# A change to a kernel

A Trainium2 kernel in raw Bass. Each change is traced through the code before it is run; then its result is given, and at the end why.

## The inputs

From the reference program:

~~~python
kernel_name = 'mk_sandwich_d1_jaxref_r4_cb061b'
_drawn_inputs = setup_inputs
def setup_inputs(seed: int=0):
    np.random.seed(seed)
    _w = jnp.asarray
    def _L0_attn_setup():
        import jax, jax.numpy as jnp
        import numpy as np
        import math
        DIM = 256
        HEADS = 16
        HEAD_DIM = DIM // HEADS
        B, N = (1, 1024)
        key = jax.random.key(seed)
        k1, k2, k3, k4 = jax.random.split(key, 4)
        content = jax.random.normal(k1, (B, N, DIM), dtype=jnp.float32)
        Wq = jnp.eye(DIM, dtype=jnp.float32) + 0.02 * jax.random.normal(k2, (DIM, DIM), dtype=jnp.float32)
        Wk = jnp.eye(DIM, dtype=jnp.float32) + 0.02 * jax.random.normal(k3, (DIM, DIM), dtype=jnp.float32)
        Wv = jnp.eye(DIM, dtype=jnp.float32) + 0.02 * jax.random.normal(k4, (DIM, DIM), dtype=jnp.float32)
        return {'content': content, 'Wq': Wq, 'Wk': Wk, 'Wv': Wv}
    _L0_attn_in = _L0_attn_setup()
    def _L0_ffn_setup():
        import jax, jax.numpy as jnp
        import numpy as np
        B, S, D = (4, 512, 256)
        E, K = (8, 2)
        DFF = 4 * D
        key = jax.random.key(seed)
        k1, k2, k3, k4 = jax.random.split(key, 4)
        x = jax.random.normal(k1, (B, S, D), dtype=jnp.float32)
        router_w = jax.random.normal(k2, (D, E), dtype=jnp.float32) * (1.0 / np.sqrt(D))
        w_fc = jax.random.normal(k3, (E, D, DFF), dtype=jnp.float32) * (1.0 / np.sqrt(D))
        w_proj = jax.random.normal(k4, (E, DFF, D), dtype=jnp.float32) * (1.0 / np.sqrt(DFF))
        return {'x': x, 'router_w': router_w, 'w_fc': w_fc, 'w_proj': w_proj}
    _L0_ffn_in = _L0_ffn_setup()
    _d = {'L0_attn_content': _L0_attn_in['content'], 'L0_attn_Wq': _L0_attn_in['Wq'], 'L0_attn_Wk': _L0_attn_in['Wk'], 'L0_attn_Wv': _L0_attn_in['Wv'], 'L0_ffn_router_w': _L0_ffn_in['router_w'], 'L0_ffn_w_fc': _L0_ffn_in['w_fc'], 'L0_ffn_w_proj': _L0_ffn_in['w_proj']}
    _x0 = _d['L0_attn_content']
    _d['L0_attn_content'] = jax.random.normal(jax.random.fold_in(jax.random.key(seed), 1), (4, 1024, 256), dtype=_x0.dtype)
    del _x0
    return _d
def setup_inputs(seed=0):
    import zlib
    import numpy as np
    out = dict(_drawn_inputs(seed))
    spreads = {}
    factors = {}
    for name, (base, spread) in spreads.items():
        noise = np.random.default_rng([zlib.crc32(name.encode()), seed]).standard_normal(out[name].shape)
        drawn = base * np.exp(spread * noise) if base else spread * noise
        out[name] = jnp.asarray(drawn.astype(out[name].dtype))
    for name, factor in factors.items():
        out[name] = (out[name] * factor).astype(out[name].dtype)
    return out
~~~

## The kernel

This version passes the check below. Parts that the changes do not touch are left out, as marked.

~~~python
import concourse.bass as bass
from concourse import mybir
from contextlib import ExitStack
def sandwich(nc, x_d, wq_d, wk_d, wv_d, router_d, wfc_d, wproj_d, out_d):
    F32, BF16, I32, U32 = mybir.dt.float32, mybir.dt.bfloat16, mybir.dt.int32, mybir.dt.uint32
    ACT = mybir.ActivationFunctionType
    ALU = mybir.AluOpType
    AX = mybir.AxisListType
    ds = bass.ds
    P = 128
    NB, N, D = x_d.shape
    H, DH = 16, D // 16
    KC = D // P
    QT = N // P
    NH = NB * H
    TT = NB * QT
    E, _, FF = wfc_d.shape
    FC = FF // P
    TOPK = 2
    NT = TT * TOPK + E - 1
    NTOK = NB * N
    CT = 512
    TPC = CT // P
# ... lines 24 to 27 left out
    EPS = 1e-5
    WSTEP = KC * FF
    assert WSTEP == FC * D and CPB == 2 and N == 1024
    qk_d = nc.dram_tensor("qk_parts", [2, 3, NB * D, N], BF16, kind="Internal").ap()
    DG = D + 2
    x2_d = nc.dram_tensor("expert_in", [NTOK + P, DG], F32, kind="Internal").ap()
# ... lines 34 to 36 left out
    x2_t = x2_d[0:NTOK, :].rearrange("(t p) d -> p t d", p=P)
    ys_t = ys_d.rearrange("(t p) d -> p t d", p=P)
    ctx = ExitStack()
    with ctx:
        def sb(name, shape, dt=F32):
            return ctx.enter_context(nc.sbuf_tensor(name, shape, dt))
        def sem(name):
            return ctx.enter_context(nc.semaphore(name))
        wfc = sb("wfc", [P, E * WSTEP])
        arena = sb("arena", [P, E * WSTEP])
        yx = sb("yx", [P, TT, D])
        x1 = sb("x1", [P, TT, D])
        KB = 256
        GH = 4
        NSL = 3
        VW = DH + 1
        GQK = GH * 2 * KB
        v_sb = arena[:, 0:NH * QT * DH]
        a0 = NH * QT * DH
        slots = [arena[:, a0:a0 + 2 * GQK], arena[:, a0 + 2 * GQK:a0 + 4 * GQK], wfc[:, 6 * WSTEP:8 * WSTEP]]
        assert a0 + 4 * GQK <= E * WSTEP and 2 * GQK == 2 * WSTEP
# ... lines 58 to 70 stand in the diff
                 for s in range(NET)]
        w0 += NET * GH * 512
        md_sb = [wfc[:, w0 + s * GH * P:w0 + (s + 1) * GH * P].rearrange("p (h q) -> p h q", h=GH) for s in range(NET)]
# ... lines 74 to 95 left out
        ident = sb("ident", [P, P])
        stats = sb("stats", [P, 2, TPC, 6])
        mv = sb("mv", [P, 2, TPC, 2])
        std = sb("std", [P, 2, TPC])
        rstd = sb("rstd", [P, 2, TPC])
        mhalf = sb("mhalf", [P, TPC])
# ... lines 102 to 113 left out
        pause = sb("pause", [P, 1])
# ... lines 115 to 118 left out
        TE = TPC * E
        lg = rt[:, 0:TE].rearrange("p (t e) -> p t e", e=E)
        top = rt[:, TE:TE + TPC * 8].rearrange("p (t e) -> p t e", e=8)
        topi = rt[:, 2 * TE:2 * TE + TPC * 8].bitcast(U32).rearrange("p (t e) -> p t e", e=8)
        slot_j = rt[:, 4 * TE:6 * TE].rearrange("p (j t e) -> p j t e", j=TOPK, e=E)
        choice = rt[:, 6 * TE:6 * TE + TPC * TOPK].rearrange("p (t j) -> p t j", j=TOPK)
        oh = rt[:, 512:512 + TOPK * TT * E].rearrange("p (j t e) -> p j t e", j=TOPK, e=E)
        oh_bf = sb("oh_bf", [P, TT, E], BF16)
        gate = sb("gate", [P, TT, 2])
# ... lines 128 to 140 left out
        lof = sb("lof", [P, TOPK, TT])
# ... lines 142 to 155 left out
        x2T = sb("x2T", [P, KC, CT])
# ... lines 157 to 174 left out
        shift = sb("shift", [P, TT])
        ps = ctx.enter_context(nc.psum_tensor("ps", [P, 8, 512], F32))
        def bk(i):
            return ps[:, i, :]
        s_w = sem("s_w")
        s_ident = sem("s_ident")
        s_const = sem("s_const")
# ... lines 182 to 200 left out
        s_max = sem("s_max")
# ... lines 202 to 207 left out
        s_ST = sem("s_ST")
        s_expB = sem("s_expB")
# ... lines 210 to 215 left out
        s_norm = sem("s_norm")
        s_zero = sem("s_zero")
        s_xin = sem("s_xin")
        s_wp = sem("s_wp")
        s_bny = sem("s_bny")
        s_vary = sem("s_vary")
        s_rsy = sem("s_rsy")
        s_bnx = sem("s_bnx")
        s_varx = sem("s_varx")
        s_rsx = sem("s_rsx")
        s_shift = sem("s_shift")
        s_add = sem("s_add")
        s_x2 = sem("s_x2")
        s_x2t = sem("s_x2t")
        s_x2e = sem("s_x2e")
        s_lg = sem("s_lg")
        s_r = sem("s_r")
        s_d2 = sem("s_d2")
        s_ex2 = sem("s_ex2")
        s_oh = sem("s_oh")
        s_rank = sem("s_rank")
        s_rt = sem("s_rt")
# ... lines 238 to 244 stand in the diff
        s_inv = sem("s_inv")
        s_tok = sem("s_tok")
        s_gs = sem("s_gs")
        s_gt = sem("s_gt")
        s_gw = sem("s_gw")
        s_ysz = sem("s_ysz")
        s_gate = sem("s_gate")
        s_tab = sem("s_tab")
        s_xs = [sem("s_xs0"), sem("s_xs1")]
# ... lines 254 to 274 left out
        U = GH * QT
        NGR = NH // GH
        MROW = 96
        MR = 3 * QT
        assert SROWS == MROW and N == 1024 and NGR == 16 and QT == 8
        HQ = QT // 2
        HALVES = (1, 0)
        BURSTS = tuple((i, 1) for i in range(QT)) + tuple((i, 0) for i in range(HQ))
        NBU = len(BURSTS)
        NCH = (NBU + HQ) * GH
# ... lines 285 to 306 left out
        at_norm = [x + 2 for x in at_turn]
# ... lines 308 to 316 left out
        at_parts = [QT * hl + QT for hl in range(GH)]
        at_ex = [QT * hl + LAG_E for hl in range(GH)]
        AT_VH = U - 2
# ... lines 320 to 326 stand in the diff
        begins = [min(b for b in range(NBU) if BURSTS[b][1] == hf) for hf in HALVES]
        pv0 = [at_piece[NPC * b] for b in begins]
# ... lines 329 to 331 left out
        for hl, x in enumerate(at_m):
            j = M_HALF[hl]
# ... lines 334 to 355 stand in the diff
        def wait_pos(eng, s, v):
            if isinstance(v, int) and v <= 0:
# ... lines 358 to 368 stand in the diff
            for cc in range(CPB):
                step(0, cc, NB > 1 or cc + 1 < CPB)
# ... lines 371 to 378 left out
        def _(sp):
# ... lines 380 to 429 left out
            with sp.Fori(0, (NGR - 1 - NSL) // NSL) as r:
                for u in range(NSL):
                    sp.wait_ge(s_ST, NCH * (NSL * r + (u + 1)))
                    load_group(NSL * r + (NSL + u), u)
            sp.wait_ge(s_ST, NCH * (NGR - NSL))
            load_group(NGR - 1, (NGR - 1) % NSL)
            def load_wproj(e):
# ... lines 437 to 466 stand in the diff
            for q in range(TT // TPC):
                sp.dma_start(yv[:, q * TPC:(q + 1) * TPC, :], ys_t[:, q * TPC:(q + 1) * TPC, :]).then_inc(s_yl[q], 16)
            sp.wait_ge(s_out, 16 * TT // TPC)
        @block.gpsimd
        def _(pool):
            pool.memset(ident[:, :], 0.0).then_inc(s_const, 1)
# ... lines 473 to 521 left out
            def split(b, cc):
                for g in range(4):
                    n = 4 * (CPB * b + cc) + g
                    pool.wait_ge(s_p2, n + 1)
                    pool.tensor_tensor(parts[g][:, 2, :], resid[g % 2], parts[g][:, 1, :],
                                       ALU.subtract).then_inc(s_p3, 1)
            with pool.Fori(0, NB) as b:
# ... lines 529 to 543 stand in the diff
                        if not live(p, back):
# ... lines 545 to 547 left out
                        pool.wait_ge(s_max, QT * h + QT)
# ... lines 549 to 574 left out
                    for b, back in due(at_mask, k):
# ... lines 576 to 578 left out
                        pool.wait_ge(s_expB, NCH * g + (chunk_of(b, GH - 1) + 1))
                        wait_pos(pool, s_pv, NBU * g + b - NET + 1)
                        q = upper(b) - P
# ... lines 582 to 592 stand in the diff
                pool.indirect_dma_start(out=xslot[t % 2], out_offset=None, in_=x2_d,
                                        in_offset=bass.IndirectOffsetOnAxis(ap=tok[:, t:t + 1], axis=0))\
                    .then_inc(s_xs[t % 2], 16)
            def scatter(t):
# ... lines 597 to 599 left out
                pool.indirect_dma_start(out=ys_d, in_=yslot[t % 2], in_offset=None,
# ... lines 601 to 607 stand in the diff
            for t in range(3):
                gather(t)
            for t in range(NT):
# ... lines 611 to 619 left out
        def _(act):
# ... lines 621 to 629 left out
            def project(b, cc, nxt):
# ... lines 631 to 639 left out
                for j in range(2):
                    act.wait_ge(s_v, 2 * c + j + 1)
                    for t in range(2):
                        i = TPC * cc + 2 * j + t
                        dst = v_sb.rearrange("p (b h i d) -> p b h i d", b=NB, h=H, i=QT)[:, ds(b, 1), :, i, :]
# ... lines 645 to 648 left out
            copy_xn(0, 0)
# ... lines 650 to 669 stand in the diff
                        h = GH * (p - back) + hl
                        act.wait_ge(s_mtp, h + 1)
                        wait_pos(act, s_ex, h)
                        nc.scalar.copy(mT[MROW:MROW + MR, :],
                                       bk(6 + HALVES[M_HALF[hl]])[MROW:MROW + MR, 0:P]).then_inc(s_mtc, 1)
                    for c, back in due(at_chunk, k):
                        if not live(p, back):
                            continue
                        g = p - back
                        act.wait_ge(s_ST, NCH * g + c + 1)
                        if is_corner(c):
# ... lines 681 to 699 stand in the diff
                                     scale=pcol[:, 0:1]).then_inc(s_hip, 1)
# ... lines 701 to 715 left out
            def root_y(q):
                act.wait_ge(s_var3, q + 1)
                nc.scalar.activation(std[:, q % 2, :], mv[:, q % 2, :, 1], ACT.Sqrt).then_inc(s_std3, 1)
# ... lines 719 to 729 left out
        def _(pe):
# ... lines 731 to 765 left out
            def chunk(p, u, c, back):
# ... lines 767 to 783 stand in the diff
                for n, back in due(at_piece, k):
# ... lines 785 to 798 left out
                    for n, (kind, q0, q1) in enumerate(segments(b, piece)):
                        if kind == "d":
                            pe.wait_ge(s_mask, NDG * g + sum(diagonal(x) for x in range(b + 1)))
                        for hl in range(GH):
                            rows, lhs, rhs = {
                                "v": (VW, vh[v][:, hl, i, :], et[:, hl, q0:q1]),
                                "n": (VW, vone[:, :], et[:, hl, q0:q1]),
                                "d": (DH, vh[v][:, hl, i, 0:DH], md_sb[b % NET][:, hl, :])}[kind]
                            ins = nc.tensor.matmul(out[32 * hl:32 * hl + rows, q0:q1], lhs, rhs,
# ... lines 808 to 837 stand in the diff
                                           start=False, stop=(t == TT - 1), skip_group_check=True)
                ins.then_inc(s_rank, 1)
            def body(p, u):
# ... lines 841 to 848 stand in the diff
                        if not live(p, back):
# ... lines 850 to 882 left out
            pe.wait_ge(s_const, NCONST)
# ... lines 884 to 904 stand in the diff
                ins.then_inc(s_inv, 1)
            pe.wait_ge(s_tab, 1)
            pe.wait_ge(s_wfc, 16 * E * KC)
            def transpose_x(t, s):
                pe.wait_ge(s_xs[s], 16 * (t // 2 + 1) if isinstance(t, int) else t * 8 + 8 * (2 - s))
# ... lines 910 to 964 left out
        def _(dve):
# ... lines 966 to 974 left out
            def ln_apply(dst, src, s, n, s_chain, chain1):
                nc.vector.reciprocal(rstd[:, s, 0:n], std[:, s, 0:n]).then_inc(s_chain, 1)
                dve.wait_ge(s_chain, chain1)
                for t in range(n):
                    ins = nc.vector.tensor_scalar(dst[t], src[t], mv[:, s, t, 0:1], rstd[:, s, t:t + 1],
# ... lines 980 to 999 stand in the diff
            def apply_c(n, s):
                rows = [xc[s][:, t, :] for t in range(TPC)]
                dve.wait_ge(s_std, n + 1)
                ln_apply(rows, rows, s, TPC, s_bn, CH * (n + 1)).then_inc(s_xn, 1)
# ... lines 1004 to 1025 left out
            apply_c(0, 0)
            copy_xn(0, 0)
# ... lines 1028 to 1040 stand in the diff
                    ins = nc.vector.max(top[:, t, :], lg[:, t, :])
                ins.then_inc(s_rt, 1)
                dve.wait_ge(s_rt, n + 2)
                nc.vector.memset(pause[:, :], 0.0)
                for t in range(TPC):
                    ins = nc.vector.max_index(topi[:, t, :], top[:, t, :], lg[:, t, :])
                ins.then_inc(s_rt, 1)
                nc.vector.tensor_tensor(gtmp[:, tiles], top[:, :, 1], top[:, :, 0], ALU.subtract).then_inc(s_d2, 1)
                dve.wait_ge(s_rt, n + 3)
                nc.vector.tensor_copy(choice, topi[:, :, 0:TOPK]).then_inc(s_rt, 1)
                dve.wait_ge(s_rt, n + 4)
                for j in range(TOPK):
                    ins = nc.vector.tensor_tensor(oh[:, j, tiles, :],
                                                  choice[:, :, j].unsqueeze(2).to_broadcast([P, TPC, E]),
# ... lines 1055 to 1067 stand in the diff
                    ins = nc.vector.tensor_reduce(posf[:, j, tiles], slot_j[:, j], AX.X, ALU.add)
# ... lines 1069 to 1145 stand in the diff
                        if k % QT == 0:
# ... lines 1147 to 1152 stand in the diff
                        g, hf = p - back, HALVES[j]
                        dve.wait_ge(s_pv, NBU * g + (ends[j] + 1))
                        wait_pos(dve, s_T4, 2 * (g - 1) + (j + 1))
                        nc.vector.tensor_copy(po_sb[:, hf * 512:(hf + 1) * 512], bk(6 + hf)).then_inc(s_poc, 1)
                    for j, back in due(at_norm, k):
                        if not live(p, back):
                            continue
                        g, v, hf = p - back, (u - back) % NSL, HALVES[j]
                        o4 = bk(6 + hf).rearrange("p (i h r) -> p i h r", i=HQ, h=GH)
                        sl = slice(HQ * hf, HQ * hf + HQ)
                        dve.wait_ge(s_T4, 2 * g + (j + 1))
                        if hf == 0:
                            dve.wait_ge(s_expB, NCH * (g + 1))
                            nc.vector.tensor_tensor(den_t[:, :, :], o4[:, :, :, DH],
                                                    den_u[:, v].rearrange("p h i -> p i h"), ALU.add).then_inc(s_dt, 1)
                            dve.wait_ge(s_dt, g + 1)
                        nc.vector.reciprocal(rden[:, sl, :], den_t[:, :, :] if hf == 0 else o4[:, :, :, DH])\
                          .then_inc(s_rc, 1)
                        dve.wait_ge(s_rc, 2 * g + (j + 1))
                        hh, bb = (GH * g) % H, (GH * g) // H
                        dst = yx[:, ds(bb * QT + HQ * hf, HQ), ds(hh * DH, GH * DH)]
# ... lines 1174 to 1184 stand in the diff
                ins.then_inc(s_r, 1)
                dve.wait_ge(s_r, n_r[0])
            dve.wait_ge(s_rank, G)
# ... lines 1188 to 1320 left out
~~~

## The check

Each version is built for the chip and then run in the instruction-level simulator with its race detector on. The run must end, and the outputs must be finite and agree with the reference within bounds. A version can fail by a data race, a semaphore race, a deadlock, NaN or inf, wrong values, a read of memory that it has not written, or a refusal by the build. The simulator fills memory that was never written with NaN and refuses most reads of bytes that still belong to an earlier tile. The race detector takes semaphore waits and drains, with what follows from them, as order. Queue order serves between TensorE's matmuls and transposes, except in the row-tile case below; on another engine it does not order a compute instruction's write after an earlier compute instruction's read, whatever the distance. It also counts as data races, when nothing orders them, two engines on one PSUM bank and 32-partition quadrant, reads included; two matmuls from different row tiles of one tiling mode into one bank and quadrant; and two Pool instructions in which different Q7 cores both read or both write the same 16 partitions, the cores being counted from each operand's start partition. A wait on an engine's compute instruction covers its earlier compute instructions. Most reads of SBUF or PSUM bytes last written under another tensor's name are refused, padding included.

## Change 1, to the kernel above

~~~diff
--- before.py
+++ after.py
@@ -58,13 +58,13 @@
         qs = [sl[:, 0:GQK].bitcast(BF16).rearrange("p (h n) -> p h n", h=GH) for sl in slots]
         ks = [sl[:, GQK:2 * GQK].bitcast(BF16).rearrange("p (h n) -> p h n", h=GH) for sl in slots]
         NPR = TOPK * TT
-        lo1 = arena[:, 6 * WSTEP:8 * WSTEP].bitcast(BF16).rearrange("p (j t l) -> p j t l", j=TOPK, l=P)
-        lo1_n = arena[:, 6 * WSTEP:8 * WSTEP].bitcast(BF16).rearrange("p (n l) -> p n l", l=P)
+        lo1 = yx[:, :, :].rearrange("p t d -> p (t d)").bitcast(BF16).rearrange("p (g w) -> p g w", g=TT // TPC)\
+            [:, :, 0:TOPK * TPC * P].rearrange("p g (j t l) -> p g j t l", j=TOPK, l=P)
         PCE, HSL = 16, 2
         HW3 = PCE * 3 * NT // 2
         hi1 = [arena[:, 4 * WSTEP + s * HW3:4 * WSTEP + (s + 1) * HW3].bitcast(BF16)
                .rearrange("p (n v c) -> p n v c", v=3, c=NT) for s in range(HSL)]
-        assert NPR * P == 4 * WSTEP and HSL * HW3 <= 2 * WSTEP and NPR % PCE == 0
+        assert HSL * HW3 <= 2 * WSTEP and NPR % PCE == 0
         NET = 3
         w0 = 0
         et_sb = [wfc[:, w0 + s * GH * 512:w0 + (s + 1) * GH * 512].rearrange("p (h q) -> p h q", h=GH)
@@ -238,7 +238,8 @@
         s_rp = sem("s_rp")
         s_lo = sem("s_lo")
         s_lo1 = sem("s_lo1")
-        s_x2w = sem("s_x2w")
+        s_x2w = [sem(f"s_x2w{i}") for i in range(TT // TPC)]
+        s_bz = sem("s_bz")
         s_hi = sem("s_hi")
         s_hip = sem("s_hip")
         s_hiv = sem("s_hiv")
@@ -320,7 +321,10 @@
         def due(at, k):
             return [(n, x // U) for n, x in enumerate(at) if x % U == k]
         assert U * 2 == NCH
-        def ebank(c):
+        LAST_RING = (4, 5, 1, 2)
+        def ebank(c, g):
+            if isinstance(g, int) and g == NGR - 1:
+                return LAST_RING[c % 4]
             return 4 + c % 2
         def live(p, back):
             return not isinstance(p, int) or 0 <= p - back < NGR
@@ -334,22 +338,38 @@
             assert 0 < (x - at_norm[j]) % U < (pv0[j] - at_norm[j]) % U
             assert M_AFTER_NORM[hl] == (at_norm[j] + (x - at_norm[j]) % U) // U, (hl, (at_norm[j] + (x - at_norm[j]) % U) // U)
         G = TT // TPC
-        LN_STEP, TAIL_END = 8, 49
-        at_stats = [LN_STEP * g + 1 for g in range(G)]
-        at_rs = [x + 2 for x in at_stats]
-        at_apply = [x + 4 for x in at_stats]
-        at_turn_x = [x + LN_STEP + 6 for x in at_stats]
+        ORDER = (0, 1, 2, 3, 4, 5, 7, 6)
+        FIRST_LN, NPAIR = 6, NGR - 6
+        FOURS = (5, 7, 6)
+        IN_TAIL = 6
+        def x2_done(g):
+            return 2 * (g + 1) if 2 * g + 1 < NPAIR else NPAIR + 1 + FOURS.index(g)
+        def ln_live(p):
+            return not isinstance(p, int) or FIRST_LN <= p < NGR
+        STEADY = {7: ("bn_y", 0), 8: ("bn_y", 1), 9: ("var_y", 0), 13: ("add", 0), 17: ("add", 1),
+                  18: ("bn_x", 0), 19: ("bn_x", 1), 20: ("var_x", 0), 24: ("scale", 0), 26: ("scale", 1)}
+        ROOT_Y, ROOT_X = 10, 21
+        at_bn_y, at_var_y, at_root_y, at_add = (0, 38), (1, 39), (1, 39), (3, 41)
+        at_bn_x, at_var_x, at_root_x, at_scale = (4, 42), (5, 44), (5, 44), (7, 46)
+        at_first = [1 + 6 * i for i in range(IN_TAIL)]
+        at_turn_x = [x + 2 * kc for x in at_first for kc in range(KC)]
         at_copy_x = [x + 1 for x in at_turn_x]
-        at_logits = [x + 2 for x in at_turn_x]
-        at_count = [x + 2 * LN_STEP + 6 for x in at_stats]
-        at_gate = [x + 2 * LN_STEP + 6 for x in at_stats]
-        def in_tail(at):
-            return sum(x < TAIL_END for x in at)
+        at_logits = [x + 4 for x in at_first]
+        at_choose = [x + 6 for x in at_first]
+        at_gate = [x + 8 for x in at_first]
+        at_count = [x + 8 for x in at_first]
+        at_place = [x + 10 for x in at_first]
+        assert FIRST_LN == 2 * NSL and 2 * NPAIR == FOURS[0] * TPC and max(at_place) < at_norm[1]
         def tail(at, p, k):
             if not isinstance(p, int) or p < NGR:
                 return []
-            return [n for n, x in enumerate(at[:in_tail(at)]) if x == U * (p - NGR) + k]
-        assert in_tail(at_stats) == in_tail(at_apply) and in_tail(at_stats) * TPC <= TT - QT
+            return [n for n, x in enumerate(at) if x == U * (p - NGR) + k]
+        def x_bank(i, kc):
+            return 0 if i < IN_TAIL or kc == 0 else 4
+        LG0 = (TT + 1) * E
+        def lg_at(i):
+            return (3, LG0 + TE * i) if i < G - 1 else (5, 0)
+        assert LG0 + TE * (G - 1) <= 512
         CRT, CRP = 5, 2
         NCONST = 26
         NZERO = 6
@@ -358,11 +378,11 @@
                 return
             eng.wait_ge(s, v)
         def groups(eng, body):
-            for p in range(NSL):
-                body(p, p)
-            with eng.Fori(0, (NGR - 1 - NSL) // NSL) as r:
+            for p in range(2 * NSL):
+                body(p, p % NSL)
+            with eng.Fori(0, (NGR - 1 - 2 * NSL) // NSL) as r:
                 for u in range(NSL):
-                    body(NSL * r + (NSL + u), u)
+                    body(NSL * r + (2 * NSL + u), u)
             for p in range(NGR - 1, NGR + 2):
                 body(p, p % NSL)
         def chunk_steps(eng, step):
@@ -437,30 +457,46 @@
                 sp.dma_start(arena[:, e * WSTEP:(e + 1) * WSTEP].rearrange("p (c d) -> p c d", c=FC),
                              wproj_d[e].rearrange("(c p) d -> p c d", p=P)).then_inc(s_wp, 16)
             assert (NGR - 3) % NSL == 1 and (NGR - 2) % NSL == 2 and (NGR - 1) % NSL == 0 and a0 == 4 * WSTEP
+            def store_x2(i):
+                g = ORDER[i]
+                sp.wait_ge(s_x2, x2_done(g))
+                sp.dma_start(x2_t[:, g * TPC:(g + 1) * TPC, 0:D], yx[:, g * TPC:(g + 1) * TPC, :]).then_inc(s_x2w[i], 16)
+            def store_gate(i):
+                g = ORDER[i]
+                sp.wait_ge(s_gt, i + 1)
+                sp.dma_start(x2_t[:, g * TPC:(g + 1) * TPC, D:DG], gate[:, g * TPC:(g + 1) * TPC, :]).then_inc(s_gw, 16)
+            for i in range(4):
+                store_x2(i)
             sp.wait_ge(s_ST, NCH * (NGR - 2))
+            for e in (6, 7):
+                load_wproj(e)
             sp.wait_ge(s_vc, NGR)
             for e in range(4):
                 load_wproj(e)
+            store_x2(4)
             sp.wait_ge(s_ST, NCH * (NGR - 1))
             for c in range(6 * KC, 8 * KC):
                 load_wfc(c)
+            store_x2(5)
             sp.wait_ge(s_pv, NBU * NGR)
             for c in range(4 * KC):
                 load_wfc(c)
             sp.wait_ge(s_T4, 2 * NGR)
             for c in range(4 * KC, 6 * KC):
                 load_wfc(c)
-            for g in range(TT // TPC):
-                sp.wait_ge(s_x2, g + 1)
-                sp.dma_start(x2_t[:, g * TPC:(g + 1) * TPC, 0:D], yx[:, g * TPC:(g + 1) * TPC, :]).then_inc(s_x2w, 16)
-            for g in range(TT // TPC):
-                sp.wait_ge(s_gt, g + 1)
-                sp.dma_start(x2_t[:, g * TPC:(g + 1) * TPC, D:DG], gate[:, g * TPC:(g + 1) * TPC, :]).then_inc(s_gw, 16)
+            for i in range(6):
+                store_gate(i)
+            for i in range(6, G):
+                store_x2(i)
+            for i in range(6, G):
+                store_gate(i)
             sp.wait_ge(s_inv, NPR // PCE)
-            for e in range(4, E):
+            for s in range(2):
+                sp.wait_ge(s_xs[s], 16)
+            for e in (4, 5):
                 load_wproj(e)
             for g in range(TT // TPC):
-                sp.wait_ge(s_add, g + 1)
+                sp.wait_ge(s_add, x2_done(g))
                 sp.dma_start(out_t[:, g * TPC:(g + 1) * TPC, :], x1[:, g * TPC:(g + 1) * TPC, :]).then_inc(s_x1o, 16)
             for s in range(2):
                 sp.wait_ge(s_ys[s], 16 * ((NT + 1 - s) // 2))
@@ -529,15 +565,15 @@
                 for cc in range(CPB):
                     split(b, cc)
             pool.wait_ge(s_const, NCONST)
-            def roots(g):
-                if g == 0:
-                    pool.wait_ge(s_zero, NZERO)
-                if g < G:
-                    pool.wait_ge(s_vary, g + 1)
-                    pool.tensor_tensor(rstd[:, 0, :], mv[:, 0, :, 1], mhalf[:, :], ALU.pow).then_inc(s_rsy, 1)
-                if g > 0:
-                    pool.wait_ge(s_varx, g)
-                    pool.tensor_tensor(rstd[:, 1, :], mv[:, 1, :, 1], mhalf[:, :], ALU.pow).then_inc(s_rsx, 1)
+            def root_y(m, n):
+                pool.wait_ge(s_vary, m + 1)
+                pool.tensor_tensor(rstd[:, 0, 0:n], mv[:, 0, 0:n, 1], mhalf[:, 0:n], ALU.pow).then_inc(s_rsy, 1)
+                pool.wait_ge(s_rsy, m + 1)
+            def root_x(m, n):
+                pool.wait_ge(s_varx, m + 1)
+                pool.tensor_tensor(rstd[:, 1, 0:n], mv[:, 1, 0:n, 1], mhalf[:, 0:n], ALU.pow).then_inc(s_rsx, 1)
+                pool.wait_ge(s_rsx, m + 1)
+            pool.wait_ge(s_zero, NZERO)
             def body(p, u):
                 for k in range(U):
                     for hl, back in due(at_parts, k):
@@ -582,11 +618,17 @@
                         pool.tensor_tensor(md_sb[b % NET], et_sb[b % NET][:, :, q:q + P], causal[:, :].unsqueeze(1).to_broadcast([P, GH, P]),
                                            ALU.mult).then_inc(s_mask, 1)
                         pool.wait_ge(s_mask, NDG * g + sum(diagonal(x) for x in range(b + 1)))
-                    for g in tail(at_rs, p, k):
-                        roots(g)
+                    if ln_live(p) and k == ROOT_Y:
+                        root_y(p - FIRST_LN, 2)
+                    if ln_live(p) and k == ROOT_X:
+                        root_x(p - FIRST_LN, 2)
+                    for n in tail(at_root_y, p, k):
+                        root_y(NPAIR + n, TPC)
+                    for n in tail(at_root_x, p, k):
+                        root_x(NPAIR + n, TPC)
             groups(pool, body)
-            for g in range(in_tail(at_rs), G + 1):
-                roots(g)
+            root_y(NPAIR + 2, TPC)
+            root_x(NPAIR + 2, TPC)
             def gather(t):
                 if t >= 2:
                     pool.wait_ge(s_me, t - 1)
@@ -601,7 +643,8 @@
                                         out_offset=bass.IndirectOffsetOnAxis(ap=tok[:, t:t + 1], axis=0),
                                         compute_op=ALU.add)\
                     .then_inc(s_ys[t % 2], 16)
-            pool.wait_ge(s_x2w, 16 * G)
+            for i in range(G):
+                pool.wait_ge(s_x2w[i], 16)
             pool.wait_ge(s_gw, 16 * G)
             pool.wait_ge(s_ysz, 16 * 5)
             pool.wait_ge(s_tok, 1)
@@ -650,20 +693,20 @@
             chunk_steps(act, project)
             act.wait_ge(s_warm, 1)
             nc.scalar.activation(warm[:, 1:2], cst0[:, 0:1], ACT.Exp).then_inc(s_warm, 1)
-            def exp_gate(g):
-                act.wait_ge(s_d2, g + 1)
+            def exp_gate(i):
+                g = ORDER[i]
+                act.wait_ge(s_d2, i + 1)
                 nc.scalar.activation(gtmp[:, g * TPC:(g + 1) * TPC], gtmp[:, g * TPC:(g + 1) * TPC],
                                      ACT.Exp).then_inc(s_ex2, 1)
-            def copy_x2(g):
-                for kc in range(KC):
-                    act.wait_ge(s_x2t, KC * g + kc + 1)
-                    nc.scalar.copy(x2T[:, kc, :], bk(kc)).then_inc(s_x2e, 1)
+            def copy_x2(i, kc):
+                act.wait_ge(s_x2t, KC * i + kc + 1)
+                nc.scalar.copy(x2T[:, kc, :], bk(x_bank(i, kc))).then_inc(s_x2e, 1)
             def body(p, u):
                 for k in range(U):
-                    for g in tail(at_copy_x, p, k):
-                        copy_x2(g)
-                    for g in tail(at_gate, p, k):
-                        exp_gate(g)
+                    for n in tail(at_copy_x, p, k):
+                        copy_x2(*divmod(n, KC))
+                    for i in tail(at_gate, p, k):
+                        exp_gate(i)
                     for hl, back in due(at_m, k):
                         if not live(p, back):
                             continue
@@ -681,19 +724,17 @@
                             hl, i = divmod(c // 4, HQ)
                             if c < 4:
                                 wait_pos(act, s_dt, g - 2)
-                            nc.scalar.activation(bk(ebank(c)), bk(ebank(c)), ACT.Exp,
+                            nc.scalar.activation(bk(ebank(c, g)), bk(ebank(c, g)), ACT.Exp,
                                                  accum_out=den_u[:, (u - back) % NSL, hl, i:i + 1]).then_inc(s_expB, 1)
                             continue
                         b, hl = divmod(3 * (c // 4) + c % 4, GH)
                         wait_pos(act, s_pv, NBU * g + b - NET + 1)
-                        nc.scalar.activation(et_sb[b % NET][:, hl, :], bk(ebank(c)), ACT.Exp).then_inc(s_expB, 1)
+                        nc.scalar.activation(et_sb[b % NET][:, hl, :], bk(ebank(c, g)), ACT.Exp).then_inc(s_expB, 1)
             groups(act, body)
-            for g in range(min(in_tail(at_copy_x), in_tail(at_gate) + 1), G):
-                if g >= in_tail(at_copy_x):
-                    copy_x2(g)
-                if g - 1 >= in_tail(at_gate):
-                    exp_gate(g - 1)
-            exp_gate(G - 1)
+            for i in range(IN_TAIL, G):
+                for kc in range(KC):
+                    copy_x2(i, kc)
+                exp_gate(i)
             for q in range(NPR // PCE):
                 act.wait_ge(s_hi, q + 1)
                 nc.scalar.activation(hi1[q % HSL][:, :, 0, :], hi1[q % HSL][:, :, 2, :], ACT.Copy,
@@ -767,17 +808,20 @@
                 if not live(p, back):
                     return
                 g, v = p - back, (u - back) % NSL
-                wait_pos(pe, s_expB, NCH * g + c - 1)
+                if isinstance(g, int) and g == NGR - 1 and c >= 2:
+                    pe.wait_ge(*((s_max, QT * NH) if c < 4 else (s_expB, NCH * g + c - 3)))
+                else:
+                    wait_pos(pe, s_expB, NCH * g + c - 1)
                 if is_corner(c):
                     hl, i = divmod(c // 4, HQ)
-                    nc.tensor.matmul(bk(ebank(c)), qs[v][0:MROW + MR, hl, i * P:(i + 1) * P],
+                    nc.tensor.matmul(bk(ebank(c, g)), qs[v][0:MROW + MR, hl, i * P:(i + 1) * P],
                                      ks[v][0:MROW + MR, hl, 512:1024], start=True, stop=True).then_inc(s_ST, 1)
                     return
                 b, hl = divmod(3 * (c // 4) + c % 4, GH)
                 i, hf = BURSTS[b]
                 if b == 0:
                     pe.wait_ge(s_ex, GH * g + hl + 1)
-                nc.tensor.matmul(bk(ebank(c)), ks[v][0:MROW + MR, hl, i * P:(i + 1) * P],
+                nc.tensor.matmul(bk(ebank(c, g)), ks[v][0:MROW + MR, hl, i * P:(i + 1) * P],
                                  qs[v][0:MROW + MR, hl, hf * 512:(hf + 1) * 512],
                                  start=True, stop=True).then_inc(s_ST, 1)
             def pieces(p, u, k):
@@ -808,30 +852,37 @@
                                                    start=(i == 0 and piece == 0 and n == 0), stop=False, skip_group_check=True)
                     if piece == NPC - 1:
                         ins.then_inc(s_pv, 1)
-            def turn_x(g):
-                if g == 0:
+            def turn_x(i, kc):
+                if i == 0 and kc == 0:
                     pe.wait_ge(s_max, QT * NH)
-                pe.wait_ge(s_x2, g + 1)
-                for kc in range(KC):
-                    wait_pos(pe, s_x2e, KC * g + kc - 1)
-                    for t in range(TPC):
-                        ins = nc.tensor.transpose(bk(kc)[:, t * P:(t + 1) * P],
-                                                  yx[:, g * TPC + t, kc * P:(kc + 1) * P], ident[:, :])
-                    ins.then_inc(s_x2t, 1)
-            def logits(g):
-                pe.wait_ge(s_x2e, KC * (g + 1))
+                pe.wait_ge(s_x2, x2_done(ORDER[i]))
+                if x_bank(i, kc) == 0:
+                    wait_pos(pe, s_x2e, KC * i + kc if i <= IN_TAIL else KC * (i - 1) + 1)
+                else:
+                    pe.wait_ge(s_expB, NCH * NGR)
+                    if i > IN_TAIL:
+                        pe.wait_ge(s_x2e, KC * i)
+                for t in range(TPC):
+                    ins = nc.tensor.transpose(bk(x_bank(i, kc))[:, t * P:(t + 1) * P],
+                                              yx[:, ORDER[i] * TPC + t, kc * P:(kc + 1) * P], ident[:, :])
+                ins.then_inc(s_x2t, 1)
+            def logits(i):
+                bank, c0 = lg_at(i)
+                pe.wait_ge(s_bz, 1)
+                pe.wait_ge(s_x2e, KC * (i + 1))
                 for t in range(TPC):
                     for kc in range(KC):
-                        ins = nc.tensor.matmul(bk(2)[:, (g * TPC + t) * E:(g * TPC + t + 1) * E],
+                        ins = nc.tensor.matmul(bk(bank)[:, c0 + t * E:c0 + (t + 1) * E],
                                                x2T[:, kc, t * P:(t + 1) * P], router[:, kc, :],
-                                               start=(kc == 0), stop=(kc == KC - 1))
+                                               start=(bank != 3 and t == 0 and kc == 0), stop=(kc == KC - 1),
+                                               skip_group_check=True)
                 ins.then_inc(s_lg, 1)
             rank = bk(3)[:, 0:(TT + 1) * E].rearrange("p (t e) -> p t e", e=E)
             def count(g):
                 pe.wait_ge(s_oh, g + 1)
                 wait_pos(pe, s_rp, CRP * (g - 1) + 1 if g else 0)
                 nc.tensor.matmul(rank[:, g * TPC:(g + 1) * TPC, :], lower[:, :], oh_bf[:, g * TPC:(g + 1) * TPC, :],
-                                 start=(g == 0), stop=False, skip_group_check=True)
+                                 start=False, stop=False, skip_group_check=True)
                 for t in range(g * TPC, (g + 1) * TPC):
                     ins = nc.tensor.matmul(rank[:, t + 1:TT + 1, :], ones[:, :],
                                            oh_bf[:, t, :].unsqueeze(1).to_broadcast([P, TT - t, E]),
@@ -841,8 +892,8 @@
                 for k in range(U):
                     for g in tail(at_count, p, k):
                         count(g)
-                    for g in tail(at_turn_x, p, k):
-                        turn_x(g)
+                    for n in tail(at_turn_x, p, k):
+                        turn_x(*divmod(n, KC))
                     for g in tail(at_logits, p, k):
                         logits(g)
                     for j, back in due(at_turn, k):
@@ -884,21 +935,18 @@
             groups(pe, body)
             pe.wait_ge(s_expB, NCH * NGR)
             pe.wait_ge(s_norm, 2 * NGR)
-            for g in range(min(in_tail(at_logits), in_tail(at_count) + 1), G):
-                if g >= in_tail(at_turn_x):
-                    turn_x(g)
-                if g >= in_tail(at_logits):
-                    logits(g)
-                if g - 1 >= in_tail(at_count):
-                    count(g - 1)
-            count(G - 1)
+            for i in range(IN_TAIL, G):
+                for kc in range(KC):
+                    turn_x(i, kc)
+                logits(i)
+                count(i)
             for q in range(NPR // PCE):
                 if q == 0:
                     pe.wait_ge(s_lo1, G)
                 pe.wait_ge(s_hip, q + 1)
                 pe.wait_ge(s_hiv, q + 1)
                 for n in range(PCE):
-                    ins = nc.tensor.matmul(bk(7)[:, 0:2 * NT], lo1_n[:, q * PCE + n, :],
+                    ins = nc.tensor.matmul(bk(7)[:, 0:2 * NT], lo1[:, (q * PCE + n) % TT // TPC, (q * PCE + n) // TT, (q * PCE + n) % TPC, :],
                                            hi1[q % HSL][:, n, 0:2, :].rearrange("p v c -> p (v c)"),
                                            start=(q == 0 and n == 0), stop=(q * PCE + n == NPR - 1),
                                            skip_group_check=True)
@@ -980,20 +1028,6 @@
                                                   ALU.subtract, ALU.mult)
                 return ins
             CH = 2 * TPC + 1
-            def ln_bn(src, s, s_chain):
-                for t in range(TPC):
-                    nc.vector.bn_stats(stats[:, s, t, :], src[t]).then_inc(s_chain, 1)
-            def ln_aggr(s, s_chain):
-                for t in range(TPC):
-                    nc.vector.bn_aggr(mv[:, s, t, :], stats[:, s, t, :]).then_inc(s_chain, 1)
-            def ln_var(s, s_chain, chain0):
-                dve.wait_ge(s_chain, chain0 + 2 * TPC)
-                return nc.vector.tensor_scalar(mv[:, s, :, 1], mv[:, s, :, 1], EPS, None, ALU.add)
-            def ln_scale(dst, src, s):
-                for t in range(TPC):
-                    ins = nc.vector.tensor_scalar(dst[t], src[t], mv[:, s, t, 0:1], rstd[:, s, t:t + 1],
-                                                  ALU.subtract, ALU.mult)
-                return ins
             def stats_c(n, s, have):
                 dve.wait_ge(s_x[s], have)
                 ln_stats([xc[s][:, t, :] for t in range(TPC)], s, TPC, s_bn, CH * n, s_var)
@@ -1028,13 +1062,12 @@
             chunk_steps(dve, project)
             dve.wait_ge(s_ve, 2 * NB * CPB)
             nc.vector.memset(ps[:, 6:8, :], 0.0).then_inc(s_poz, 1)
-            def rows(buf, g):
-                return [buf[:, g * TPC + t:g * TPC + t + 1, :] for t in range(TPC)]
             rank = bk(3)[:, 0:(TT + 1) * E].rearrange("p (t e) -> p t e", e=E)
-            def choose(g):
-                tiles, n = ds(g * TPC, TPC), CRT * g
-                dve.wait_ge(s_lg, g + 1)
-                nc.vector.tensor_copy(lg, bk(2)[:, ds(g * TE, TE)].rearrange("p (t e) -> p t e", e=E)).then_inc(s_rt, 1)
+            def choose(i):
+                g, n, (bank, c0) = ORDER[i], CRT * i, lg_at(i)
+                tiles = ds(g * TPC, TPC)
+                dve.wait_ge(s_lg, i + 1)
+                nc.vector.tensor_copy(lg, bk(bank)[:, c0:c0 + TE].rearrange("p (t e) -> p t e", e=E)).then_inc(s_rt, 1)
                 dve.wait_ge(s_rt, n + 1)
                 nc.vector.memset(pause[:, :], 0.0)
                 for t in range(TPC):
@@ -1055,13 +1088,14 @@
                                                   iota_e[:, :].unsqueeze(1).to_broadcast([P, TPC, E]), ALU.is_equal)
                 ins.then_inc(s_rt, 1)
                 dve.wait_ge(s_rt, n + 5)
-                nc.vector.tensor_tensor(oh_bf[:, tiles, :], oh[:, 0, tiles, :], oh[:, 1, tiles, :],
+                nc.vector.tensor_tensor(oh_bf[:, i * TPC:(i + 1) * TPC, :], oh[:, 0, tiles, :], oh[:, 1, tiles, :],
                                         ALU.add).then_inc(s_oh, 1)
-            def place(g):
-                tiles, n = ds(g * TPC, TPC), CRP * g
-                dve.wait_ge(s_rank, g + 1)
+            def place(i):
+                g, n = ORDER[i], CRP * i
+                tiles = ds(g * TPC, TPC)
+                dve.wait_ge(s_rank, i + 1)
                 for j in range(TOPK):
-                    ins = nc.vector.tensor_tensor(slot_j[:, j], oh[:, j, tiles, :], rank[:, tiles, :], ALU.mult)
+                    ins = nc.vector.tensor_tensor(slot_j[:, j], oh[:, j, tiles, :], rank[:, i * TPC:(i + 1) * TPC, :], ALU.mult)
                 ins.then_inc(s_rp, 1)
                 dve.wait_ge(s_rp, n + 1)
                 for j in range(TOPK):
@@ -1069,77 +1103,127 @@
                 ins.then_inc(s_rp, 1)
                 dve.wait_ge(s_rp, n + 2)
                 nc.vector.tensor_copy(loi[:, 0, :, :], posf[:, :, tiles]).then_inc(s_lo, 1)
-                dve.wait_ge(s_lo, 3 * g + 1)
+                dve.wait_ge(s_lo, 3 * i + 1)
                 nc.vector.tensor_scalar(loi[:, 1, :, :], loi[:, 0, :, :], P - 1, None, ALU.bitwise_and).then_inc(s_lo, 1)
-                dve.wait_ge(s_lo, 3 * g + 2)
+                dve.wait_ge(s_lo, 3 * i + 2)
                 nc.vector.tensor_copy(lof[:, :, tiles], loi[:, 1, :, :]).then_inc(s_lo, 1)
-                if g == 0:
+                if i == 0:
                     dve.wait_ge(s_zero, NZERO)
-                    dve.wait_ge(s_ST, NCH * (NGR - 2))
-                dve.wait_ge(s_lo, 3 * g + 3)
+                dve.wait_ge(s_x2w[i], 16)
+                dve.wait_ge(s_lo, 3 * i + 3)
                 for j in range(TOPK):
-                    ins = nc.vector.tensor_tensor(lo1[:, j, tiles, :], lof[:, j, tiles].unsqueeze(2).to_broadcast([P, TPC, P]),
+                    ins = nc.vector.tensor_tensor(lo1[:, g, j, :, :], lof[:, j, tiles].unsqueeze(2).to_broadcast([P, TPC, P]),
                                                   iota_l[:, :].unsqueeze(1).to_broadcast([P, TPC, P]), ALU.is_equal)
                 ins.then_inc(s_lo1, 1)
                 e = gtmp[:, tiles]
-                dve.wait_ge(s_ex2, g + 1)
+                dve.wait_ge(s_ex2, i + 1)
                 nc.vector.tensor_scalar(gsum[:, :], e, 1.0, None, ALU.add).then_inc(s_gate, 1)
-                dve.wait_ge(s_gate, 2 * g + 1)
+                dve.wait_ge(s_gate, 2 * i + 1)
                 nc.vector.reciprocal(gate[:, tiles, 0], gsum[:, :]).then_inc(s_gate, 1)
-                dve.wait_ge(s_gate, 2 * g + 2)
+                dve.wait_ge(s_gate, 2 * i + 2)
                 nc.vector.scalar_tensor_tensor(out=gate[:, tiles, 1], in0=e, scalar=-1.0, in1=gate[:, tiles, 0],
                                                op0=ALU.add, op1=ALU.mult).then_inc(s_gt, 1)
-            def ln_first(g):
-                y, x = g < G, 0 < g <= G
-                if g == 0:
-                    dve.wait_ge(s_const, NCONST)
-                    dve.wait_ge(s_norm, 2 * (NGR - QT // 2))
-                if g == G - QT // TPC:
-                    dve.wait_ge(s_norm, 2 * NGR)
-                if y:
-                    ln_bn(rows(yx, g), 0, s_bny)
-                if x:
-                    dve.wait_ge(s_add, g)
-                    ln_bn(rows(x1, g - 1), 1, s_bnx)
-                if y:
-                    dve.wait_ge(s_bny, 2 * TPC * g + TPC)
-                if x:
-                    dve.wait_ge(s_bnx, 2 * TPC * (g - 1) + TPC)
+            def tile(buf, t):
+                return buf[:, ds(t, 1), :]
+            def bn_y(t, j):
+                nc.vector.bn_stats(stats[:, 0, j, :], tile(yx, t)).then_inc(s_bny, 1)
+            def bn_x(t, j):
+                nc.vector.bn_stats(stats[:, 1, j, :], tile(x1, t)).then_inc(s_bnx, 1)
+            def var_y(c0, n):
+                dve.wait_ge(s_bny, c0 + n)
                 nc.vector.memset(pause[:, :], 0.0)
-                if y:
-                    ln_aggr(0, s_bny)
-                if x:
-                    ln_aggr(1, s_bnx)
-                if y:
-                    ln_var(0, s_bny, 2 * TPC * g).then_inc(s_vary, 1)
-                if x:
-                    ln_var(1, s_bnx, 2 * TPC * (g - 1)).then_inc(s_varx, 1)
-            def ln_second(g):
-                y, x = g < G, 0 < g <= G
-                if 0 <= g - 2 < G:
-                    choose(g - 2)
-                if 0 <= g - 3 < G:
-                    place(g - 3)
-                if y:
-                    if g == 0:
+                for j in range(n):
+                    nc.vector.bn_aggr(mv[:, 0, j, :], stats[:, 0, j, :]).then_inc(s_bny, 1)
+                dve.wait_ge(s_bny, c0 + 2 * n)
+                nc.vector.tensor_scalar(mv[:, 0, 0:n, 1], mv[:, 0, 0:n, 1], EPS, None, ALU.add).then_inc(s_vary, 1)
+            def var_x(c0, n):
+                dve.wait_ge(s_bnx, c0 + n)
+                nc.vector.memset(pause[:, :], 0.0)
+                for j in range(n):
+                    nc.vector.bn_aggr(mv[:, 1, j, :], stats[:, 1, j, :]).then_inc(s_bnx, 1)
+                dve.wait_ge(s_bnx, c0 + 2 * n)
+                nc.vector.tensor_scalar(mv[:, 1, 0:n, 1], mv[:, 1, 0:n, 1], EPS, None, ALU.add).then_inc(s_varx, 1)
+            def add(t, j):
+                return nc.vector.scalar_tensor_tensor(out=tile(x1, t), in0=tile(yx, t), scalar=rstd[:, 0, j:j + 1],
+                                                      in1=tile(x1, t), op0=ALU.mult, op1=ALU.add)
+            def keep_shift(t, n):
+                nc.vector.tensor_tensor(shift[:, ds(t, n)], mv[:, 0, 0:n, 0], rstd[:, 0, 0:n], ALU.mult).then_inc(s_shift, 1)
+            def scale(t, j):
+                return nc.vector.tensor_scalar(tile(yx, t), tile(x1, t), mv[:, 1, j, 0:1], rstd[:, 1, j:j + 1],
+                                               ALU.subtract, ALU.mult)
+            def steady(p, k):
+                step, j = STEADY[k]
+                m = p - FIRST_LN
+                t0 = 2 * m
+                if step == "bn_y":
+                    if j == 0:
+                        dve.wait_ge(s_norm, 2 * p - 4)
+                        nc.vector.memset(pause[:, :], 0.0)
+                    bn_y(t0 + j, j)
+                elif step == "var_y":
+                    var_y(4 * m, 2)
+                elif step == "add":
+                    if j == 0:
                         dve.wait_ge(s_xin, 16)
-                    dve.wait_ge(s_rsy, g + 1)
-                    for t in range(TPC):
-                        row = g * TPC + t
-                        ins = nc.vector.scalar_tensor_tensor(out=x1[:, row, :], in0=yx[:, row, :], scalar=rstd[:, 0, t:t + 1],
-                                                             in1=x1[:, row, :], op0=ALU.mult, op1=ALU.add)
-                    ins.then_inc(s_add, 1)
-                    nc.vector.tensor_tensor(shift[:, g * TPC:(g + 1) * TPC], mv[:, 0, :, 0], rstd[:, 0, :],
-                                            ALU.mult).then_inc(s_shift, 1)
-                if x:
-                    dve.wait_ge(s_rsx, g)
-                    ln_scale(rows(yx, g - 1), rows(x1, g - 1), 1).then_inc(s_x2, 1)
+                        dve.wait_ge(s_rsy, m + 1)
+                        add(t0, 0)
+                    else:
+                        add(t0 + 1, 1).then_inc(s_add, 1)
+                        keep_shift(t0, 2)
+                elif step == "bn_x":
+                    if j == 0:
+                        dve.wait_ge(s_add, m + 1)
+                        nc.vector.memset(pause[:, :], 0.0)
+                    bn_x(t0 + j, j)
+                elif step == "var_x":
+                    var_x(4 * m, 2)
+                elif j == 0:
+                    dve.wait_ge(s_rsx, m + 1)
+                    scale(t0, 0)
+                else:
+                    scale(t0 + 1, 1).then_inc(s_x2, 1)
+            def four_bn_y(n):
+                dve.wait_ge(s_norm, 2 * (NGR - GH) if n == 0 else 2 * NGR - 1 if n == 1 else 2 * NGR)
+                for j in range(TPC):
+                    bn_y(TPC * FOURS[n] + j, j)
+            def four_add(n):
+                dve.wait_ge(s_rsy, NPAIR + n + 1)
+                for j in range(TPC):
+                    ins = add(TPC * FOURS[n] + j, j)
+                ins.then_inc(s_add, 1)
+                keep_shift(TPC * FOURS[n], TPC)
+            def four_bn_x(n):
+                dve.wait_ge(s_add, NPAIR + n + 1)
+                for j in range(TPC):
+                    bn_x(TPC * FOURS[n] + j, j)
+            def four_scale(n):
+                dve.wait_ge(s_rsx, NPAIR + n + 1)
+                for j in range(TPC):
+                    ins = scale(TPC * FOURS[n] + j, j)
+                ins.then_inc(s_x2, 1)
+            def four_c0(n):
+                return 4 * NPAIR + 2 * TPC * n
             def body(p, u):
                 for k in range(U):
-                    for g in tail(at_stats, p, k):
-                        ln_first(g)
-                    for g in tail(at_apply, p, k):
-                        ln_second(g)
+                    if isinstance(p, int) and p == NGR and k == 0:
+                        dve.wait_ge(s_max, QT * NH)
+                        nc.vector.memset(bk(3), 0.0).then_inc(s_bz, 1)
+                    for n in tail(at_bn_y, p, k):
+                        four_bn_y(n)
+                    for n in tail(at_var_y, p, k):
+                        var_y(four_c0(n), TPC)
+                    for n in tail(at_add, p, k):
+                        four_add(n)
+                    for n in tail(at_bn_x, p, k):
+                        four_bn_x(n)
+                    for n in tail(at_var_x, p, k):
+                        var_x(four_c0(n), TPC)
+                    for n in tail(at_scale, p, k):
+                        four_scale(n)
+                    for i in tail(at_choose, p, k):
+                        choose(i)
+                    for i in tail(at_place, p, k):
+                        place(i)
                     if live(p, 0):
                         hl, i = divmod(k, QT)
                         dve.wait_ge(s_S, U * p + k + 1)
@@ -1147,6 +1231,8 @@
                             wait_pos(dve, s_sp, 4 * (GH * p + hl - 1))
                         nc.vector.tensor_reduce(negmax[:, hl % 2, i:i + 1], ps[:, 2 * (k % 2):2 * (k % 2) + 2, :],
                                                 AX.XY, ALU.max, negate=True).then_inc(s_max, 1)
+                    if ln_live(p) and k in STEADY:
+                        steady(p, k)
                     for j, back in due(at_poc, k):
                         if not live(p, back):
                             continue
@@ -1174,11 +1260,17 @@
                         nc.vector.tensor_tensor(dst.rearrange("p i (h d) -> p i h d", h=GH), o4[:, :, :, 0:DH],
                                                 rden[:, sl, :].unsqueeze(3).to_broadcast([P, HQ, GH, DH]),
                                                 ALU.mult).then_inc(s_norm, 1)
+            dve.wait_ge(s_const, NCONST)
             groups(dve, body)
-            for g in range(in_tail(at_stats), G + 2):
-                if g <= G:
-                    ln_first(g)
-                ln_second(g)
+            four_bn_y(2)
+            var_y(four_c0(2), TPC)
+            four_add(2)
+            four_bn_x(2)
+            var_x(four_c0(2), TPC)
+            choose(6)
+            four_scale(2)
+            place(6)
+            choose(7)
             n_r = [0]
             def link(ins):
                 n_r[0] += 1
~~~

### Trace

1. Hunks in order.
 - `lo1` moves from `arena[:, 6*WSTEP:8*WSTEP]` to views of `yx`; `lo1_n` and one clause of an assert go.
 - `s_x2w` becomes eight semaphores; `s_bz` is new.
 - `ebank(c, g)` gives the last group a ring of banks 4, 5, 1, 2.
 - The tail schedule is rewritten: `ORDER`, `x2_done`, `STEADY`, `at_*`, `x_bank`, `lg_at`.
 - `groups` peels six trips ahead of its loop.
 - SP: x2 and gate stores are interleaved with weight loads; wproj 6 and 7 load earlier.
 - Pool: `root_y` and `root_x` replace `roots`; the x2 wait is split eight ways.
 - ACT: `exp_gate`, `copy_x2` and the exp banks take new indices.
 - PE: `chunk` waits, `turn_x`, `logits` and `count` (start=False) change, as does the lhs of the inverse matmul.
 - DVE: `choose`/`place` index by position i, LayerNorm is split into steady steps and fours, and bank 3 gets a memset.

2. Sizes. NB=4, QT=8, TT=32, E=8, TPC=4, G=8, NGR=16, U=32, NCH=64, NPR=64, TE=32, WSTEP=2048.
 `groups`: p=0..5, then (15-6)//3=3 trips giving 3r+6+u = 6..14, then 15, 16, 17. The slot is p%3 throughout. All groups are covered once.

3. `lo1`. `yx` holds 8192 fp32 = 16384 bf16, so 2048 bf16 per group of four tiles. `[0:1024]` is j(2) x t(4) x l(128), the first two tiles' bytes.
 Inverse index for m=q*16+n: g=(m%32)//4, j=m//32, t=m%4. At m=37: g=1, j=1, t=1, which is tile 5 of choice 1. That is right.
 Is `yx` of group g still being read when `lo1[:, g]` is written? The store is awaited by `dve.wait_ge(s_x2w[i], 16)`. The transposes precede count(i) on PE, awaited by `s_rank`. Closed.

4. `x2_done`: g=0..4 give 2, 4, 6, 8, 10; g=5 gives 11; g=7 gives 12; g=6 gives 13. DVE increments `s_x2` ten times in p=6..15 and then for fours 5, 7, 6. The counts agree.
 SP progress: `store_x2(4)` follows the waits on `s_ST` 64*14 and `s_vc` 16; `store_x2(5)` follows `s_ST` 64*15. None of these needs place(4) or place(5). `store_gate(0..5)` comes before `store_x2(6)`, and place(0..5) come before the last four. No cycle shows.

5. Last ring. Chunk 2 goes to bank 1 and chunk 3 to bank 2, after `s_max` >= 512, so every DVE read of the scores in banks 0..3 is over.
 Could that wait stall PE before it issues the last scores? Chunk 4 is b=0, hl=3 and needs `s_ex` of head 3, whose maxima end at k=31. `at_parts[3]`=32 must precede it. At two chunks a step, chunk 2 stands about one step earlier, which is 32 or later if extraction comes after 32. `at_chunk` is left out, so this rests on that inference.
 Chunk c>=4 waits `NCH*g + c - 3`, the exp of chunk c-4, which is its ring's previous user. Chunks 0 and 1 keep the old wait, and the earlier group's chunks 62 and 63 used banks 4 and 5. Closed.

6. Bank 0 and `x2T`. turn_x(0,0) waits `s_max` 512. turn_x(i,kc) for i<=6 in bank 0 waits `s_x2e` >= 2i+kc, so all earlier copies are done. (6,1) goes to bank 4 after `s_expB` 1024. (7,0) waits 13, the copy of (6,0); (7,1) waits 14.
 ACT overwrites `x2T` only after a transpose issued behind logits(i-1) on PE, and that wait covers the earlier matmuls. Closed.

7. Bank 3 values. DVE waits `s_max` 512, then `nc.vector.memset(bk(3), 0.0)` increments `s_bz`. Rank uses columns 0..263; the logits of i=0..6 use 264+32i, ending at 488. All matmuls there have start=False. By the Trainium skill's PSUM page, a zero memset with no `first_mm` gives the same sum whatever the bits. Values are sound. Positions i index `oh_bf` and `rank`, while g indexes `oh` and `posf`; a permuted order within an expert still gives distinct slots.

8. Bank 3 in time. It now serves both logits and rank. Tail positions are: logits(i) at 6i+5, choose(i) at 6i+7, count(i) at 6i+9, place(i) at 6i+11, and logits(i+1) at 6i+11.
 The PE order of writes to bank 3 is logits(0), count(0), logits(1), count(1), and so on.
 - choose(i) copies from bank 3 after `s_lg`. The next PE write there is count(i), which waits `s_oh` i+1, incremented behind that copy through `s_rt`. Ordered.
 - place(i) reads `rank[:, i*TPC:(i+1)*TPC, :]` (bank 3) after `dve.wait_ge(s_rank, i + 1)`. The next PE write there is logits(i+1). Does anything hold it back?

9. Case i=0. PE at k=9 issues count(0) and turn_x(1,1); at k=11 it issues logits(1), whose waits are `pe.wait_ge(s_bz, 1)` and `pe.wait_ge(s_x2e, 4)`. `s_bz` was met at position 0. `s_x2e` 4 comes from ACT copy_x2(1,1) at k=10, which waits only `s_x2t` 4, a PE increment. turn_x(1,·) needs `s_x2` 4, long met. ACT's exp_gate(0) waits `s_d2` 1, raised in choose(0) before the rank read. Printed chunk and piece waits are `s_expB`, `s_max` and `s_mask`.
 The rank read raises `s_rp` to 1; on PE only count(1) at k=15 waits for it (`CRP*(g-1)+1`), and that is behind logits(1). In the other direction, DVE has waited only for `s_rank` 1, which count(0) raised before logits(1).
 So the two `tensor_tensor` reads of bank 3 on DVE and the logits(1) matmuls into bank 3 columns 296..327 have no order. Both span all partitions. Disjoint columns do not help: the PSUM page says two engines on one bank and quadrant collide.

10. Could an unprinted PE body wait supply the order? It would have to await a DVE increment made in or after place(0), which stands at k=11 near the top of that DVE step, while logits(1) is near the top of PE's k=11. A pipelined PE wait at k<=10 looks back, not forward. The same pair repeats at 17, 23, 29 and 35 (place(1..4) with logits(2..5)), so a chance wait would have to occur five times.
 place(5) at 41 against logits(6) differs: PE waits `s_norm` 32 after the loop, and the last norm should stand behind place(5). logits(7) is in bank 5. Those are ordered.

11. Remaining places. `load_wproj(6)` and `(7)` write arena 6..8 WSTEP, slot 1, whose last user is group 13; `s_ST` 64*14 covers it. lo1 no longer lies there. The Pool root operands are SBUF with 2 or 4 columns, and each is followed by its own wait.

12. Weighing. The step 9 collision depends on no data, only on a missing edge for five pairs. The deadlock question of step 5 looks closed. The forecast is a PSUM bank conflict between DVE's rank read in `place` and PE's next `logits`, first for place(0) and logits(1).

Verdict before the run: it fails with a data race (chance of passing: 14 in 100).

### Result

The version failed with a data race.

~~~text
PsumBankConflict: PSUM bank conflict (core 0): PE WRITE(ps) and the earlier DVE READ(ps) both use PSUM bank 3, partitions 0-31, and nothing orders them: the earlier instruction is DVE instruction #1044 and engine PE is only synchronized with DVE instructions through #1042.
Prior Instruction I-13164 : DVE TensorTensor out=[dt.float32@rt_set+160:[[1024, 128], [1, 32]]] in=[dt.float32@rt_set+768:[[1024, 128], [1, 32]], dt.float32@ps_set+1536:[[4096, 128], [1, 32]]] op=AluOpType.mult  update:S[s_rp]++1
Current Instruction I-9894 :  PE Matmult wait:S[s_x2e]>=4 out=[dt.float32@ps_set+1832:[[4096, 128], [1, 8]]] in=[dt.float32@router_set:[[16, 128], [1, 8]], dt.float32@x2T_set:[[1024, 128], [1, 128]]] start_tensor_calc=False stop_tensor_calc=False tile_size=(128, 128) tile_position=(0, 0) 
~~~

## Trying a fix

Step 9 found this: DVE #1044, at ps+1536, is the second rank multiply of `place(0)`; PE I-9894, at ps+1832 (column 296), belongs to `logits(1)` and waits only `s_x2e`>=4. `logits` needs the preceding place's `s_rp` count whenever its bank is 3.

~~~diff
--- before.py
+++ after.py
@@ -870,4 +870,6 @@
                 bank, c0 = lg_at(i)
                 pe.wait_ge(s_bz, 1)
+                if bank == 3:
+                    wait_pos(pe, s_rp, CRP * (i - 1) + 1)
                 pe.wait_ge(s_x2e, KC * (i + 1))
                 for t in range(TPC):
~~~

The wait counts 1, 3, 5, 7, 9 and 11 for positions 1 to 6, each raised by the multiply that ends the rank reads. It needs only `count(i-1)`, issued two steps earlier, and earlier DVE work. The new risk is a cycle: `place(i-1)` and `logits(i)` stand at one step, and left-out PE waits could point forward, which seems unlikely. A hidden fault in the large rewrite weighs more. Chance of passing: 77 in 100.

The patched version passed the check.

The run confirms that the `s_rp` wait orders each rank read before the next bank 3 logits, with no cycle in the simulator; the patched version was not run on a chip. It cures the fault and keeps bank 3 shared; the logits can no longer overlap that read. The forecast's "stand at one step" and "issued two steps earlier" hold for positions 1 to 5; `logits(6)` stands after the loop. Its "whenever its bank is 3" is too wide: position 0 has no preceding place, and `wait_pos` skips its count of -1. For position 6 the wait may repeat an order that `s_norm` already gives; that rests on left-out positions.

## Why change 1 failed

The rule comes from the check and the Trainium skill's PSUM page: two engines on one bank and quadrant collide, reads included, even at disjoint columns. Before the change `logits` wrote `bk(2)`, so of `logits` and `count`, DVE's rank read in bank 3 needed protection only from `count`, which waits for `s_rp`. By that page, a chip that overlaps the two raises `PSUM_COLLISION` and mostly returns wrong reads; whether they overlap there is not run.

The trace in hindsight. Step 9 decided it, on the pairing set up in step 8, and the message names that pair. One list in step 9 is short: the printed `chunk` also waits for `s_ex` when `b == 0`, and the result shows that this wait does not order the pair. Steps 7 and 10 hold where they count rank columns 0..263, logits ending at 488, and five pairs.

Step 5 rested on the left-out `at_chunk`; step 10 inferred the unprinted PE waits and the place of the last norm. The result settles the step 10 doubt for the first pair: no hidden wait orders it. The patched version keeps the last group's four-bank ring and the `s_x2w` stores, so in the simulator neither deadlocks nor races.

To carry over. When a change moves a matmul output into a PSUM bank that another engine reads, list every PE write to that bank in issue order and, for each access by the other engine to the same 32-partition quadrant, find the waits that order the two, whichever comes first; disjoint columns do not separate them.
